# A change to a kernel

A Trainium2 kernel in raw Bass. Each change is traced through the code before it is run; then its result is given, and at the end why.

## The inputs

From the reference program:

~~~python
kernel_name = 'mk_prb_d4_jaxref_r8_578ae8'
~~~

The reference program's inputs, by name, type and shape:

~~~text
L0_attn_x: float32 [8, 512, 128]
L0_attn_Wq: float32 [128, 128]
L0_attn_bq: float32 [128]
L0_attn_Wk: float32 [128, 128]
L0_attn_bk: float32 [128]
L0_attn_Wv: float32 [128, 128]
L0_attn_bv: float32 [128]
L0_attn_temperature: float32 [16, 1, 1]
L0_ffn_w_gate: int32 [384, 128]
L0_ffn_w_up: int32 [384, 128]
L0_ffn_w_down: int32 [128, 384]
L1_attn_Wq: float32 [128, 128]
L1_attn_bq: float32 [128]
L1_attn_Wk: float32 [128, 128]
L1_attn_bk: float32 [128]
L1_attn_Wv: float32 [128, 128]
L1_attn_bv: float32 [128]
L1_attn_Wo: float32 [128, 128]
L1_attn_bo: float32 [128]
L1_ffn_r1_w: float32 [64, 134]
L1_ffn_r1_b: float32 [64]
L1_ffn_r2_w: float32 [32, 64]
L1_ffn_w_up: float32 [32, 512, 128]
L1_ffn_w_down: float32 [32, 128, 256]
L1_ffn_a_up: float32 [16, 256, 128]
L1_ffn_a_down: float32 [16, 128, 128]
L2_attn_Wq: float32 [128, 128]
L2_attn_Wk: float32 [128, 128]
L2_attn_Wv: float32 [128, 128]
L2_attn_Wm1: float32 [32, 128]
L2_attn_bm1: float32 [32]
L2_attn_Wm2: float32 [16, 32]
L2_attn_bm2: float32 [16]
L2_attn_Wproj: float32 [128, 128]
L2_attn_Wfc: float32 [512, 128]
L2_attn_Wcp: float32 [128, 512]
L2_ffn_w_g: float32 [8, 128]
L2_ffn_c_fc: float32 [8, 128, 512]
L2_ffn_c_proj: float32 [8, 512, 128]
L3_attn_Wq: float32 [128, 128]
L3_attn_Wk: float32 [128, 128]
L3_attn_Wv: float32 [128, 128]
L3_attn_Wb: float32 [128, 4]
L3_attn_conv_q_w: float32 [128, 4]
L3_attn_conv_k_w: float32 [128, 4]
L3_attn_conv_v_w: float32 [128, 4]
L3_attn_ms_w3: float32 [128, 3]
L3_attn_ms_w15: float32 [128, 15]
L3_attn_ms_w31: float32 [128, 31]
L3_attn_kernel_mix_w: float32 [96, 32]
L3_attn_channel_mixer_w: float32 [128, 128]
L3_attn_fusion_w1: float32 [140, 256]
L3_attn_fusion_b1: float32 [256]
L3_attn_fusion_w2: float32 [256, 12]
L3_attn_fusion_b2: float32 [12]
L3_attn_o_norm_w: float32 [32]
L3_attn_Wo: float32 [128, 128]
L3_ffn_v_first: float32 [4, 256, 128]
L3_ffn_capital_shares: float32 [3]
L3_ffn_ln1_w: float32 [128]
L3_ffn_ln1_b: float32 [128]
L3_ffn_ln2_w: float32 [128]
L3_ffn_ln2_b: float32 [128]
L3_ffn_Wr: float32 [128, 128]
L3_ffn_Wv: float32 [128, 128]
L3_ffn_Wo: float32 [128, 128]
L3_ffn_Ws: float32 [128, 128]
L3_ffn_K_rwkv: float32 [2, 128, 512]
L3_ffn_V_rwkv: float32 [2, 512, 128]
L3_ffn_conf_rwkv: float32 [2, 128]
L3_ffn_W1: float32 [128, 128]
L3_ffn_W2: float32 [128, 128]
L3_ffn_W3: float32 [128, 128]
L3_ffn_conf_trans: float32 [128]
L3_ffn_w_diff: float32 [128]
L3_ffn_W_aff: float32 [128, 3]
L3_ffn_W_bridge: float32 [128, 128]
~~~

## The kernel

This version passes the check below. Parts that the changes do not touch are left out, as marked.

~~~python
from contextlib import ExitStack
import numpy as np
import concourse.bass as bass
from concourse import mybir
F32 = mybir.dt.float32
I32 = mybir.dt.int32
U32 = mybir.dt.uint32
BF16 = mybir.dt.bfloat16
ALU = mybir.AluOpType
ACT = mybir.ActivationFunctionType
AX = mybir.AxisListType
NB, T, C = 8, 512, 128
R = T // 128
NTOK = NB * T
H0 = 16
HD = C // H0
# ... lines 17 to 20 left out
    def sb(self, name, shape, dt=F32):
        return self.ctx.enter_context(self.nc.sbuf_tensor(name, shape, dt))
    def ps(self, name, shape, dt=F32):
        return self.ctx.enter_context(self.nc.psum_tensor(name, shape, dt))
    def sem(self, name):
        self.sems.append(self.nc.alloc_semaphore(name))
        return self.sems[-1]
# ... lines 28 to 31 left out
def layer_norm(nc, g, tag, src, dst, dst_T, scale=1.0, bias=None):
    ctx = ExitStack()
    with ctx:
# ... lines 35 to 41 left out
        X = src[:].rearrange("p b r c -> p (b r) c")
        XN = dst[:].rearrange("p b r c -> p (b r) c")
        def bc(v):
            return v[:].unsqueeze(2).broadcast_to([128, NB * R, C])
        with nc.Block() as block:
            @block.vector
            def _(v):
                v.tensor_reduce(mean[:], X, AX.X, ALU.add)
# ... lines 50 to 56 left out
                v.tensor_reduce(rstd[:], square[:], AX.X, ALU.add)
# ... lines 58 to 60 left out
                v.reciprocal(mean[:], rstd[:])
# ... lines 62 to 64 left out
            def _(a):
                a.wait_ge(var_ready, 1)
                a.activation(rstd[:], rstd[:], ACT.Sqrt).then_inc(std_ready, 1)
                for b in range(NB):
                    a.wait_ge(turned, b + 1)
                    a.activation(dst_T[:, b].rearrange("c (p r) -> c r p", r=R),
                                 ps[:, b % 2].rearrange("c (r p) -> c r p", r=R), ACT.Identity, scale=scale,
                                 bias=0.0 if bias is None else bias).then_inc(copied, 1)
            @block.tensor
            def _(pe):
                pe.wait_ge(xn_ready, 1)
                for b in range(NB):
                    if b >= 2:
                        pe.wait_ge(copied, b - 1)
                    for r in range(R):
                        m = pe.transpose(ps[:, b % 2, r * 128:(r + 1) * 128], dst[:, b, r, :], g.ident[:])
                    m.then_inc(turned, 1)
TERMS = 6
LEFT_PART = (0, 0, 1, 0, 2, 1)
RIGHT_PART = (0, 1, 0, 2, 0, 1)
def split_parts(v, x, rest, parts):
    v.tensor_copy(parts[0], x)
    v.drain()
    v.tensor_tensor(rest, x, parts[0], ALU.subtract)
    v.drain()
    v.tensor_copy(parts[1], rest)
    v.drain()
    v.tensor_tensor(rest, rest, parts[1], ALU.subtract)
    v.drain()
    return v.tensor_copy(parts[2], rest)
def load_heads(sp, rows, dst, b, half, order, sem):
# ... lines 96 to 107 stand in the diff
            Wq, Wk, Wv = (k1.sb(f"a0_w{n}", [C, C]) for n in "qkv")
            bkv = k1.sb("a0_bkv", [128, 2, C])
            bq = k1.sb("a0_bq", [C, 1])
            temp = k1.sb("a0_temp", [128, 1])
            xb = k1.sb("a0_xb", [C, 2, T])
            KV = k1.sb("a0_KV", [128, 2, 2 * T])
            rest = k1.sb("a0_rest", [128, 2 * T])
            parts = k1.sb("a0_parts", [128, 2, 3, 2 * T], BF16)
# ... lines 116 to 121 stand in the diff
                    for t, src in ((Wq[:], w["L0_attn_Wq"]), (Wk[:], w["L0_attn_Wk"]), (Wv[:], w["L0_attn_Wv"]),
                                   (bkv[:, 0], w["L0_attn_bk"].unsqueeze(0).broadcast_to([128, C])),
                                   (bkv[:, 1], w["L0_attn_bv"].unsqueeze(0).broadcast_to([128, C])),
                                   (bq[:], w["L0_attn_bq"].unsqueeze(1)),
                                   (temp[:], w["L0_temp_rows"])):
                        sp.dma_start(t, src).then_inc(S["loaded"], 16)
# ... lines 128 to 138 stand in the diff
                    for s in range(2):
                        pool.tensor_copy(xb[:, s], g.XT[:, s]).then_inc(S["xb_ready"], 1)
                    with pool.Fori(0, NB // 2 - 1) as i:
                        for s in range(2):
                            pool.wait_ge(S["kv_read"], i * 2 + s + 1)
# ... lines 144 to 150 stand in the diff
                    pe.wait_ge(S["loaded"], 7 * 16)
                    with pe.Fori(0, NB // 2) as i:
                        for s in range(2):
                            pe.wait_ge(S["xb_ready"], i * 2 + s + 1)
                            xr = xb[:, s].rearrange("c (p r) -> c r p", r=R)
                            for n, W in enumerate((Wk, Wv)):
                                for r in range(R):
                                    pe.matmul(ps[s][:, n, r * C:(r + 1) * C], xr[:, r], W[:], start=True, stop=True)
                            pe.matmul(ps[s][:, 2], Wq[:], xb[:, s], start=True, stop=True).then_inc(S["projected"], 1)
                @block.scalar
                def _(a):
                    a.wait_ge(S["loaded"], 7 * 16)
                    with a.Fori(0, NB // 2) as i:
                        for s in range(2):
                            b = i * 2 + s
                            a.wait_ge(S["projected"], b + 1)
                            a.activation(QT[:, b], ps[s][:, 2].rearrange("c (p r) -> c r p", r=R), ACT.Identity,
                                         bias=bq[:]).then_inc(S["q_read"], 1)
                @block.vector
                def _(v):
                    v.wait_ge(S["loaded"], 7 * 16)
                    with v.Fori(0, NB // 2) as i:
                        for s in range(2):
                            b = i * 2 + s
                            v.drain()
                            v.wait_ge(S["projected"], b + 1)
                            for n in range(2):
                                m = v.tensor_tensor(KV[:, s, n * T:(n + 1) * T].rearrange("p (r c) -> p r c", r=R),
                                                ps[s][:, n].rearrange("p (r c) -> p r c", r=R),
                                                bkv[:, n].unsqueeze(1).broadcast_to([128, R, C]), ALU.add)
                            m.then_inc(S["kv_read"], 1)
                            v.drain()
                            v.tensor_scalar(KV[:, s, 0:T], KV[:, s, 0:T], temp[:], None, ALU.mult)
                            v.drain()
# ... lines 185 to 290 stand in the diff
    with ctx:
        k = Core(nc, ctx)
        wi = [k.sb(f"f0_wi{n}", [C, NH * 128], I32) for n in range(3)]
        wf = [k.sb(f"f0_wf{n}", [C, NH * 128]) for n in range(3)]
        sig = k.sb("f0_sig", [128, T])
        Hd = k.sb("f0_H", [128, NH, T])
        ps_g = k.ps("f0_g", [128, NH, T])
        ps_u = k.ps("f0_u", [128, NH, T])
        ps_o = k.ps("f0_o", [128, T])
        S = {n: g.sem(f"f0_{n}") for n in ("loaded", "weights", "gu", "sig", "h", "out", "added")}
        with nc.Block() as block:
            @block.sync
            def _(sp):
                for t, n in zip(wi, ("L0_wgT", "L0_wuT", "L0_wdT")):
                    sp.dma_start(t[:], w[n]).then_inc(S["loaded"], 16)
            @block.vector
            def _(v):
                v.wait_ge(S["loaded"], 48)
                for n in range(3):
                    v.tensor_copy(wf[n][:], wi[n][:])
# ... lines 311 to 314 left out
                with v.Fori(0, NB) as b:
# ... lines 316 to 323 left out
                    v.tensor_tensor(xb, xb, ps_o[:], ALU.add)
# ... lines 325 to 334 left out
            def _(pe):
                pe.wait_ge(S["weights"], 1)
                with pe.Fori(0, NB) as b:
# ... lines 338 to 342 left out
                    for r in range(R):
                        for m_ in range(NH):
                            m = pe.matmul(ps_o[:, r * C:(r + 1) * C], Hd[:, m_].rearrange("h (p r) -> h r p", r=R)[:, r],
                                          wf[2][:, m_ * 128:(m_ + 1) * 128], start=(m_ == 0), stop=(m_ == NH - 1))
                    m.then_inc(S["out"], 1)
def attention1(nc, g, w):
    SCALE = float(1.0 / np.sqrt(HD))
    HH = H0 // 2
    VW = 9 * HD
    KR = HD * TERMS
    VF = 656
    ctx = ExitStack()
    with ctx:
        k = Core(nc, ctx)
        rows_q, rows_k = (nc.dram_tensor(f"a1_rows_{n}", (NB, 3, 2, 64, T), BF16, kind="Internal").ap() for n in "qk")
        v_rows = nc.dram_tensor("a1_v_rows", (NB, 128, R, C), F32, kind="Internal").ap()
        max_rows = nc.dram_tensor("a1_max_rows", (3, H0 * R // 2, 128), BF16, kind="Internal").ap()
        c1 = ExitStack()
        with c1:
# ... lines 362 to 367 left out
            QK = k1.sb("a1_QK", [128, 2 * T])
            t2 = k1.sb("a1_t2", [128, 2 * T])
            parts = k1.sb("a1_parts", [128, 2, 3, 2 * T], BF16)
# ... lines 371 to 375 left out
            spilled = [g.sem(f"a1p_spilled{i}") for i in range(2)]
            with nc.Block() as block:
                @block.sync
                def _(sp):
                    for t, src in ((W, w["L1_W"]), (bqk, w["L1_bqk"]),
                                   (bv, w["L1_attn_bv"].unsqueeze(0).broadcast_to([128, C])), (trig, w["rope"])):
                        sp.dma_start(t[:], src).then_inc(S["loaded"], 16)
                    with sp.Fori(0, NB // 2) as i:
                        for s in range(2):
                            b = i * 2 + s
                            sp.wait_ge(S["parts_ready"], b + 1)
                            for n, rows in enumerate((rows_q, rows_k)):
                                sp.dma_start(rows[b].rearrange("t u p s -> (u p) t s"),
                                             parts[:, s, :, n * T:(n + 1) * T]).then_inc(spilled[s], 16)
                            sp.dma_start(v_rows[b], Vb[:, s]).then_inc(spilled[s], 16)
                    for s in range(2):
                        sp.wait_ge(spilled[s], NB // 2 * 48)
                @block.gpsimd
                def _(pool):
# ... lines 395 to 397 left out
                    with pool.Fori(0, NB // 2 - 1) as i:
# ... lines 399 to 401 left out
                        for s in range(2):
                            pool.wait_ge(spilled[s], i * 48 + 48)
# ... lines 404 to 424 left out
                def _(v):
                    v.wait_ge(S["loaded"], 4 * 16)
                    with v.Fori(0, NB // 2) as i:
                        for s in range(2):
# ... lines 429 to 440 left out
                            v.tensor_tensor(Vb[:, s], ps_v[s][:].rearrange("p (r c) -> p r c", r=R),
                                            bv[:].unsqueeze(1).broadcast_to([128, R, C]), ALU.add
                                            ).then_inc(S["v_read"], 1)
                            v.drain()
                            split_parts(v, QK[:], t2[:], [parts[:, s, n] for n in range(3)]
# ... lines 446 to 450 left out
        Qh, Kh = (k.sb(f"a1_{n}h", [128, H0, T], BF16) for n in "QK")
        Vb = k.sb("a1_V", [128, R, C])
        V1 = k.sb("a1_V1", [128, R, 2, VF])
        nmax = [k.sb(f"a1_nmax{i}", [128, HH, R]) for i in range(2)]
# ... lines 455 to 457 left out
        NE = 6
        E = k.sb("a1_E", [128, NE, 2, T])
        OZ = k.sb("a1_OZ", [VW, 2, T])
        rZ = k.sb("a1_rZ", [64, T])
        ps_s = [k.ps(f"a1_scores{i}", [128, 2, T]) for i in range(2)]
        ps_f = k.ps("a1_first", [128, 2, T])
        ps_o = k.ps("a1_out", [128, T])
        ps_p = k.ps("a1_proj", [128, T])
        S = {n: g.sem(f"a1_{n}") for n in (
            "loaded", "zeroed", "v_loaded", "v_ready", "first_scores", "max_ready", "max_turned", "max_split",
            "max_spilled", "max_moved", "scores_ready", "exp_ready", "used", "sum_ready", "spread", "out_read",
            "y_ready", "y_read")}
        head_sem = [g.sem(f"a1_heads{i}") for i in range(2)]
        NU = H0 * 2
        NHU = NU // 2
# ... lines 473 to 475 left out
        def wait(eng, sem, b, n):
            value = b + n
            if not isinstance(value, int) or value > 0:
                eng.wait_ge(sem, value)
        def batches(eng, body):
            body(0, False, True)
            with eng.Fori(1, NB - 1) as b:
                body(b, True, True)
            body(NB - 1, True, False)
        with nc.Block() as block:
            @block.sync
            def _(sp):
                sp.dma_start(bo[:], w["L1_attn_bo"].unsqueeze(0).broadcast_to([128, C])).then_inc(S["loaded"], 16)
                sp.dma_start(Wo[:], w["L1_Wo"]).then_inc(S["loaded"], 16)
                sp.dma_start(sel[64:VW], w["sum_spread"]).then_inc(S["loaded"], 16)
                sp.wait_ge(S["zeroed"], 1)
                for n in range(3):
                    sp.dma_start(Kh[KR + n:KR + n + 1], w["ones_row"]).then_inc(S["loaded"], 16)
                def load(b, half):
                    load_heads(sp, rows_q, Qh, b, half, LEFT_PART, head_sem[half])
                    load_heads(sp, rows_k, Kh, b, half, RIGHT_PART, head_sem[half])
                def max_to_rows(b, half):
# ... lines 498 to 501 left out
                    sp.dma_start(Qh[KR:KR + 3, 8 * half:8 * half + 8],
                                 max_rows.rearrange("n (h r) s -> n h (r s)", r=R)).then_inc(S["max_moved"], 16)
                load(0, 0)
                sp.dma_start(Vb[:], v_rows[0]).then_inc(S["v_loaded"], 16)
                load(0, 1)
                max_to_rows(0, 0)
                with sp.Fori(0, NB - 1) as b:
# ... lines 509 to 511 left out
                    sp.wait_ge(S["scores_ready"], b * NU + NHU)
                    load(b + 1, 0)
                    max_to_rows(b + 1, 0)
                    sp.wait_ge(S["scores_ready"], b * NU + NU)
                    load(b + 1, 1)
                max_to_rows(NB - 1, 1)
            @block.vector
            def _(v):
                v.memset(Qh[:], 0.0)
                v.memset(Kh[:], 0.0)
# ... lines 522 to 526 left out
                m.then_inc(S["zeroed"], 1)
                v.wait_ge(S["loaded"], NC_ * 16)
                def place_v(q):
                    for r in range(R):
                        m = v.tensor_copy(V1[:, r, q, 0:640].rearrange("p (h x) -> p h x", x=80)[:, :, 0:HD],
                                          Vb[:, r, 64 * q:64 * q + 64].rearrange("p (h i) -> p h i", i=HD))
                    m.then_inc(S["v_ready"], 1)
                def maxima(b, half):
                    for u in range(NHU):
                        h, rr = divmod(u, 2)
                        v.wait_ge(S["first_scores"], b * NU + half * NHU + u + 1)
                        v.tensor_reduce(nmax[half][:, h, 2 * rr:2 * rr + 2], ps_f[:], AX.X, ALU.max,
                                        negate=True).then_inc(S["max_ready"], 1)
# ... lines 540 to 544 left out
                def finish(b, half, more):
                    v.drain()
                    v.wait_ge(S["used"], b * NU + (half + 1) * NHU)
                    v.tensor_copy(OZ[:, half], ps_o[0:VW, :]).then_inc(S["sum_ready"], 1)
# ... lines 549 to 553 left out
                    v.reciprocal(rZ[:], ps_p[0:64, :])
                    v.drain()
                    v.tensor_tensor(OZ[0:64, half], OZ[0:64, half], rZ[:], ALU.mult).then_inc(S["out_read"], 1)
                def add_y(b):
                    v.wait_ge(S["y_ready"], b + 1)
                    xr = g.X[:, b]
                    v.tensor_tensor(xr, xr, ps_p[:].rearrange("p (r c) -> p r c", r=R), ALU.add).then_inc(S["y_read"], 1)
                    v.drain()
                    v.tensor_tensor(xr, xr, bo[:].unsqueeze(1).broadcast_to([128, R, C]), ALU.add)
# ... lines 563 to 566 left out
                def body(b, has_prev, has_next):
                    if has_prev:
                        add_y(b - 1)
                    maxima(b, 1)
                    finish(b, 0, has_next)
                    if has_next:
                        maxima(b + 1, 0)
                    finish(b, 1, has_next)
                    v.drain()
                batches(v, body)
                add_y(NB - 1)
            @block.scalar
            def _(a):
                def body(b, has_prev, has_next):
                    for u in range(NU):
                        a.wait_ge(S["scores_ready"], b * NU + u + 1)
                        wait(a, S["used"], b * NU, u - NE + 1)
                        a.activation(E[:, (u + 2 * (u // NHU)) % NE], ps_s[u % 2][:], ACT.Exp, scale=SCALE
                                     ).then_inc(S["exp_ready"], 1)
                batches(a, body)
            @block.tensor
            def _(pe):
                pe.wait_ge(S["loaded"], NC_ * 16)
                def first_scores(b, half, u):
                    h, rr = divmod(u, 2)
                    if u == 0:
                        pe.wait_ge(head_sem[half], b * (2 * TERMS * 16) + 2 * TERMS * 16)
                    wait(pe, S["max_ready"], b * NU, half * NHU + u)
                    for i in range(2):
                        r = 2 * rr + i
                        m = pe.matmul(ps_f[:, i], Qh[0:KR, half * HH + h, r * 128:(r + 1) * 128],
                                      Kh[0:KR, half * HH + h, :], start=True, stop=True)
                    m.then_inc(S["first_scores"], 1)
                def turn_max(b, half):
                    pe.wait_ge(S["max_ready"], b * NU + (half + 1) * NHU)
                    pe.matmul(ps_p[0:NM, 0:128], nmax[half][:].rearrange("p h r -> p (h r)"), g.ident[:],
                              start=True, stop=True).then_inc(S["max_turned"], 1)
                def scores(b, u):
                    h, rr = divmod(u, 2)
                    wait(pe, S["exp_ready"], b * NU, u - 1)
                    for i in range(2):
                        r = 2 * rr + i
                        m = pe.matmul(ps_s[u % 2][:, i], Kh[:, h, r * 128:(r + 1) * 128], Qh[:, h, :],
                                      start=True, stop=True)
                    m.then_inc(S["scores_ready"], 1)
                def outputs(b, u):
                    h, rr = divmod(u, 2)
                    q, hq = divmod(h, HH)
                    pe.wait_ge(S["exp_ready"], b * NU + u + 1)
                    if u % NHU == 0:
                        pe.wait_ge(S["v_ready"], b * 2 + q + 1)
                        wait(pe, S["sum_ready"], b * 2, q)
                    for i in range(2):
                        r = 2 * rr + i
                        m = pe.matmul(ps_o[0:VW, :], V1[:, r, q, hq * VW:(hq + 1) * VW],
                                      E[:, (u + 2 * (u // NHU)) % NE, i], start=(u % NHU == 0 and i == 0),
                                      stop=(u % NHU == NHU - 1 and i == 1))
                    m.then_inc(S["used"], 1)
# ... lines 625 to 639 left out
                def step(b, half, nb, nhalf, has_prev, has_next):
                    pe.wait_ge(S["max_moved"], b * 32 + half * 16 + 16)
                    for u in range(NHU + 2):
                        ahead = [2 * (u - FIRST_AT[0]), 2 * (u - FIRST_AT[0]) + 1] if has_next and u in FIRST_AT else []
                        if u < NHU:
                            scores(b, half * NHU + u)
# ... lines 646 to 662 left out
                def body(b, has_prev, has_next):
                    step(b, 0, b, 1, has_prev, True)
                    step(b, 1, b + 1, 0, has_prev, has_next)
                batches(pe, body)
                project(NB - 1)
def attention2(nc, g, w):
# ... lines 669 to 672 left out
    with ctx:
# ... lines 674 to 684 left out
        gate, keep, kv, state = (k.sb(f"a2_{n}", [128, 2, T]) for n in ("gate", "keep", "kv", "state"))
# ... lines 686 to 693 left out
        S = {n: g.sem(f"a2_{n}") for n in (
            "loaded", "hid_done", "hid_ready", "gate_done", "gate_ready", "k_done", "v_done", "q_done", "kv_ready",
            "state_ready", "summed", "yT_ready", "y_done", "y_ready", "ms_ready", "rms_ready", "yn_ready", "yn_turned",
            "ynT_ready", "fc_done", "fc_ready", "mlp_done", "mlp_read")}
        with nc.Block() as block:
# ... lines 699 to 753 left out
            def _(a):
                with a.Fori(0, NB) as b:
                    a.wait_ge(S["hid_done"], b + 1)
                    a.activation(hid[:], ps_t[0:32, :], ACT.Relu, bias=bm1[:]).then_inc(S["hid_ready"], 1)
# ... lines 758 to 778 left out
            def _(v):
                with v.Fori(0, NB) as b:
                    for t in range(NT):
# ... lines 782 to 786 left out
                        v.tensor_tensor(kv[:, s], kv[:, s], ps_v[:], ALU.mult).then_inc(S["kv_ready"], 1)
# ... lines 788 to 885 left out
def turn_rows(nc, g, tag, src, dst, E):
    ctx = ExitStack()
    with ctx:
# ... lines 889 to 892 left out
        with nc.Block() as block:
# ... lines 894 to 908 left out
            def _(a):
                with a.Fori(0, NB) as b:
                    a.wait_ge(turned, b + 1)
                    a.copy(dst[:, b].rearrange("e (p r) -> e r p", r=R),
                           ps[0:E, :].rearrange("e (r p) -> e r p", r=R)).then_inc(read, 1)
def ffn1(nc, g, w):
    NE, CAP = 32, int(1.25 * NTOK / 32)
    NS = NE * CAP
    HALF = CAP // 2
    ctx = ExitStack()
    with ctx:
# ... lines 920 to 933 left out
        with c1:
# ... lines 935 to 945 left out
            with nc.Block() as block:
# ... lines 947 to 985 left out
                def _(a):
# ... lines 987 to 990 left out
                    with a.Fori(0, NB) as b:
# ... lines 992 to 995 left out
                        a.activation(hT[:], ps_h[:], ACT.Gelu, bias=b1[:]).then_inc(S["h_ready"], 1)
# ... lines 997 to 1015 left out
        with c2:
# ... lines 1017 to 1020 left out
            with nc.Block() as block:
# ... lines 1022 to 1048 left out
                def _(a):
                    a.wait_ge(sub, 1)
                    a.activation(P[:], P[:], ACT.Exp).then_inc(ex, 1)
# ... lines 1052 to 1148 left out
        with c4:
# ... lines 1150 to 1165 left out
            with nc.Block() as block:
                @block.sync
                def _(sp):
                    rows = g.slots1.rearrange("(e p two) c -> e p two c", p=HALF, two=2)
                    def load(e, s):
                        sp.dma_start(xe[:, s], rows[e]).then_inc(loaded[s], 16)
                        sp.dma_start(up[:, s, 0:4], w["L1_up"][e]).then_inc(loaded[s], 16)
                        sp.dma_start(down[:, s, 0:2], w["L1_down"][e]).then_inc(loaded[s], 16)
# ... lines 1174 to 1246 left out
def ffn2(nc, g, w):
    NE, CAP = 8, int(1.25 * NTOK * 2 / 8)
# ... lines 1249 to 1251 left out
    with ctx:
# ... lines 1253 to 1263 left out
        with c1:
# ... lines 1265 to 1268 left out
            S = {n: g.sem(f"f2_{n}") for n in ("loaded", "xb_ready", "logits", "gap_ready", "exp_ready")}
            with nc.Block() as block:
                @block.sync
                def _(sp):
                    sp.dma_start(wg[:], w["L2_wg"]).then_inc(S["loaded"], 16)
                    sp.dma_start(rev[:], w["rev32"][:, 32 - NE:32]).then_inc(S["loaded"], 16)
                @block.vector
                def _(v):
# ... lines 1277 to 1284 left out
                    v.wait_ge(S["exp_ready"], 1)
# ... lines 1286 to 1293 left out
                def _(a):
                    a.wait_ge(S["gap_ready"], 1)
                    a.activation(q[:], q[:], ACT.Exp).then_inc(S["exp_ready"], 1)
# ... lines 1297 to 1353 left out
        with c4:
# ... lines 1355 to 1377 left out
            with nc.Block() as block:
                @block.sync
                def _(sp):
                    def load(t, s):
                        sp.dma_start(xe[:, s].rearrange("p h c -> p (h c)"), in_rows[t]).then_inc(xl[s], 16)
# ... lines 1383 to 1392 left out
                def _(pool):
                    def load(e, s):
                        pool.dma_start(up[:, s], w["L2_ffn_c_fc"][e]).then_inc(wl[s], 16)
                        pool.dma_start(down[:, s], w["L2_proj"][e]).then_inc(wl[s], 16)
# ... lines 1397 to 1473 left out
def ffn3(nc, g, w):
# ... lines 1475 to 1477 left out
    with ctx:
# ... lines 1479 to 1489 left out
        with c1:
            k1 = Core(nc, c1)
            rows = k1.sb("f3_rows", [128, NB, R, C])
# ... lines 1493 to 1495 left out
            ps_r, ps_v, ps_s, ps_2, ps_o = (k1.ps(f"f3_ps_{n}", [128, T]) for n in "rvs2o")
            S = {n: g.sem(f"f3_{n}") for n in ("loaded", "rvs_done", "r_ready", "st_ready", "s2_done", "sg_ready",
                                               "p_ready", "o_done", "o_read")}
            with nc.Block() as block:
# ... lines 1500 to 1503 left out
                def _(pe):
                    pe.wait_ge(S["loaded"], 16)
                    with pe.Fori(0, NB) as b:
# ... lines 1507 to 1509 left out
                        pe.matmul(ps_s[:], W[:, 3], x, start=True, stop=True).then_inc(S["rvs_done"], 1)
# ... lines 1511 to 1519 left out
                def _(a):
                    with a.Fori(0, NB) as b:
                        a.wait_ge(S["rvs_done"], b + 1)
                        a.activation(rg[:], ps_r[:], ACT.Sigmoid).then_inc(S["r_ready"], 1)
                        a.copy(st[:], ps_s[:]).then_inc(S["st_ready"], 1)
# ... lines 1525 to 1647 left out
def attention3(nc, g, w):
    H, D, CH = 4, 32, 32
    NC = T // CH
# ... lines 1651 to 1654 left out
    with ctx:
# ... lines 1656 to 1659 left out
        spill = {n: nc.dram_tensor(f"a3_spill_{n}", (NB, 128, T), F32, kind="Internal").ap() for n in ("q", "k", "vb", "kb", "o")}
# ... lines 1661 to 1663 left out
        with c1:
# ... lines 1665 to 1680 left out
            spilled = [g.sem(f"a3a_spilled{i}") for i in range(2)]
            with nc.Block() as block:
                @block.sync
                def _(sp):
                    for t, n in ((W, "L3_Wqkvb"), (cw, "L3_cw"), (low, "L3_low"), (hm, "L3_hm"), (ones_h, "L3_ones_h")):
                        sp.dma_start(t[:], w[n]).then_inc(S["loaded"], 16)
                    with sp.Fori(0, NB) as b:
                        sp.wait_ge(S["k_ready"], b + 1)
                        for n, src in (("q", y[:, 0]), ("k", y[:, 1]), ("vb", vb[:]), ("kb", kb[:])):
                            sp.dma_start(spill[n][b], src).then_inc(spilled[0], 16)
                        sp.wait_ge(S["A_ready"], b + 1)
                        sp.dma_start(mats.rearrange("(b g p) c h e -> b (p c) g (h e)", b=NB, p=4)[b], A[:]
                                     ).then_inc(spilled[1], 16)
                    sp.wait_ge(spilled[0], NB * 64)
                    sp.wait_ge(spilled[1], NB * 16)
# ... lines 1696 to 1713 left out
                def _(a):
                    with a.Fori(0, NB) as b:
# ... lines 1716 to 1724 left out
                        a.activation(nrm[:], ps_n[:], ACT.Sqrt, bias=small[:]).then_inc(S["roots_ready"], 1)
# ... lines 1726 to 1768 left out
                def _(pool):
                    pool.sem_inc(S["free"], 1)
                    with pool.Fori(0, NB) as b:
                        pool.wait_ge(spilled[0], b * 64 + 64)
                        pool.wait_ge(spilled[1], b * 16 + 16)
# ... lines 1774 to 1815 left out
        with c3:
# ... lines 1817 to 1831 left out
            ps_c, ps_k, ps_o = (k3.ps(f"a3_ps_{n}", [128, NC, D]) for n in "cko")
            S = {n: g.sem(f"a3c_{n}") for n in ("const", "loaded", "used", "big_ready", "u_done", "u_ready", "w_done",
                                                "l_done", "w_read", "l_read", "wS_done", "u2_ready", "kU_done",
                                                "S_ready", "o_done", "oT_ready", "stored", "oT_free")}
            with nc.Block() as block:
                @block.sync
                def _(sp):
                    sp.dma_start(incl[:], w["L3_incl"]).then_inc(S["const"], 16)
                    def load(b):
                        for t, n in ((q, "q"), (kk, "k"), (vb, "vb"), (kb, "kb")):
                            sp.dma_start(t[:], spill[n][b]).then_inc(S["loaded"], 16)
                        for h in range(H):
                            sp.dma_start(inv[32 * h:32 * h + 32], invs[b, h].rearrange("n c e -> c n e")
                                         ).then_inc(S["loaded"], 16)
# ... lines 1846 to 1939 left out
        with c4:
# ... lines 1941 to 1961 left out
            ps_s, ps_y = k4.ps("a3_ps_s", [C, T]), k4.ps("a3_ps_y", [128, T])
# ... lines 1963 to 1965 left out
            with nc.Block() as block:
# ... lines 1967 to 1975 left out
                def _(pe):
# ... lines 1977 to 2002 left out
                    def norm_sums(b):
                        pe.wait_ge(S["sq_ready"], b + 1)
                        pe.matmul(ps_s[:], ones_h[:], o2[:], start=True, stop=True).then_inc(S["s_done"], 1)
# ... lines 2006 to 2024 left out
                def _(a):
                    with a.Fori(0, NB) as b:
# ... lines 2027 to 2033 left out
                        a.activation(lg[:], lg[:], ACT.Exp).then_inc(S["exp_ready"], 1)
                        a.wait_ge(S["s_done"], b + 1)
                        a.activation(o2[:], ps_s[:], ACT.Sqrt, scale=1.0 / D, bias=eps[:]).then_inc(S["root_ready"], 1)
                        a.wait_ge(S["o_ready"], b + 1)
                @block.vector
                def _(v):
# ... lines 2040 to 2057 left out
                    with v.Fori(0, NB) as b:
# ... lines 2059 to 2072 left out
                        v.wait_ge(S["exp_ready"], b + 1)
# ... lines 2074 to 2094 left out
def build(nc, w, out):
    ctx = ExitStack()
    with ctx:
        g = Core(nc, ctx)
        g.X = g.sb("X", [128, NB, R, C])
# ... lines 2100 to 2102 left out
        g.slots1 = nc.dram_tensor("slots1", (5120, C), F32, kind="Internal").ap()
# ... lines 2104 to 2106 left out
        zeroed = g.sem("zeroed")
# ... lines 2108 to 2110 left out
        with nc.Block() as block:
            @block.vector
            def _(v):
                v.memset(zeros[:], 0.0).then_inc(zeroed, 1)
            @block.sync
            def _(sp):
                sp.wait_ge(zeroed, 1)
                for rows in (g.slots1, g.slots2):
                    flat = rows.rearrange("(p n) c -> p (n c)", p=128)
                    for i in range(flat.shape[1] // 1280):
                        sp.dma_start(flat[:, i * 1280:(i + 1) * 1280], zeros[:]).then_inc(zeroed, 16)
                sp.wait_ge(zeroed, 1 + 16 * 12)
# ... lines 2123 to 2149 left out
def layout(inputs):
# ... lines 2151 to 2187 left out
    part = np.arange(128)
# ... lines 2189 to 2243 left out
~~~

## The check

Each version is built for the chip and then run in the instruction-level simulator with its race detector on. The run must end, and the outputs must be finite and agree with the reference within bounds. A version can fail by a data race, a semaphore race, a deadlock, NaN or inf, wrong values, a read of memory that it has not written, or a refusal by the build. The simulator fills memory that was never written with NaN and refuses most reads of bytes that still belong to an earlier tile. The race detector takes semaphore waits and drains, with what follows from them, as order. Queue order serves between TensorE's matmuls and transposes, except in the row-tile case below; on another engine it does not order a compute instruction's write after an earlier compute instruction's read, whatever the distance. It also counts as data races, when nothing orders them, two engines on one PSUM bank and 32-partition quadrant, reads included; two matmuls from different row tiles of one tiling mode into one bank and quadrant; and two Pool instructions in which different Q7 cores both read or both write the same 16 partitions, the cores being counted from each operand's start partition. A wait on an engine's compute instruction covers its earlier compute instructions. Most reads of SBUF or PSUM bytes last written under another tensor's name are refused, padding included.

## Change 1, to the kernel above

~~~diff
--- before.py
+++ after.py
@@ -96,12 +96,24 @@
     for t in range(TERMS):
         sp.dma_start(dst[HD * t:HD * t + HD, 8 * half:8 * half + 8],
                      rows[b, order[t], half].rearrange("(h i) s -> i h s", i=HD)).then_inc(sem, 16)
+LEFT_COPIES = ((0, 0, 3), (1, 3, 2), (2, 5, 1))
+RIGHT_RUNS = ((0, 0, 3), (0, 3, 2), (0, 5, 1))
+def spill_left(sp, rows, parts, sem):
+    for part, t, n in LEFT_COPIES:
+        sp.dma_start(rows[:, t:t + n], parts[:, part].unsqueeze(1).broadcast_to([128, n, T])).then_inc(sem, 16)
+def spill_right(sp, rows, parts, sem):
+    for part, t, n in RIGHT_RUNS:
+        sp.dma_start(rows[:, t:t + n], parts[:, part:part + n]).then_inc(sem, 16)
+def load_rows(eng, rows, dst, sem):
+    for x in range(2):
+        eng.dma_start(dst[64 * x:64 * x + HD * TERMS],
+                      rows.rearrange("(x p d) t s -> x (d t) p s", x=2, d=HD)[x]).then_inc(sem, 16)
 def attention0(nc, g, w):
     ctx = ExitStack()
     with ctx:
         k = Core(nc, ctx)
         QT = k.sb("a0_QT", [C, NB, R, 128])
-        rows_k, rows_v = (nc.dram_tensor(f"a0_rows_{n}", (NB, 3, 2, 64, T), BF16, kind="Internal").ap() for n in "kv")
+        rows_k, rows_v = (nc.dram_tensor(f"a0_rows_{n}", (NB, 128, TERMS, T), BF16, kind="Internal").ap() for n in "kv")
         c1 = ExitStack()
         with c1:
             k1 = Core(nc, c1)
@@ -116,6 +128,7 @@
             ps = [k1.ps(f"a0_proj{i}", [128, 3, T]) for i in range(2)]
             S = {n: g.sem(f"a0p_{n}") for n in ("loaded", "xb_ready", "projected", "kv_read", "q_read", "parts_ready", "free")}
             spilled = [g.sem(f"a0p_spilled{i}") for i in range(2)]
+            NSP = 2 * 3 * 16
             with nc.Block() as block:
                 @block.sync
                 def _(sp):
@@ -128,11 +141,10 @@
                     with sp.Fori(0, NB // 2) as i:
                         for s in range(2):
                             sp.wait_ge(S["parts_ready"], i * 2 + s + 1)
-                            for n, rows in enumerate((rows_k, rows_v)):
-                                sp.dma_start(rows[i * 2 + s].rearrange("t u p s -> (u p) t s"),
-                                             parts[:, s, :, n * T:(n + 1) * T]).then_inc(spilled[s], 16)
+                            spill_left(sp, rows_k[i * 2 + s], parts[:, s, :, 0:T], spilled[s])
+                            spill_right(sp, rows_v[i * 2 + s], parts[:, s, :, T:2 * T], spilled[s])
                     for s in range(2):
-                        sp.wait_ge(spilled[s], NB * 16)
+                        sp.wait_ge(spilled[s], NB // 2 * NSP)
                 @block.gpsimd
                 def _(pool):
                     pool.sem_inc(S["free"], 2)
@@ -144,7 +156,7 @@
                             pool.wait_ge(S["q_read"], i * 2 + s + 1)
                             pool.tensor_copy(xb[:, s], g.XT[:, i * 2 + s + 2]).then_inc(S["xb_ready"], 1)
                         for s in range(2):
-                            pool.wait_ge(spilled[s], i * 32 + 32)
+                            pool.wait_ge(spilled[s], i * NSP + NSP)
                             pool.sem_inc(S["free"], 1)
                 @block.tensor
                 def _(pe):
@@ -185,106 +197,128 @@
                             v.wait_ge(S["free"], b + 1)
                             split_parts(v, KV[:, s], rest[:], [parts[:, s, n] for n in range(3)]
                                         ).then_inc(S["parts_ready"], 1)
-        NU = H0 * 2
-        NE = 6
-        LAG = 3
-        Kh, Vh = (k.sb(f"a0_{n}h", [128, H0, T], BF16) for n in "KV")
-        QS = k.sb("a0_QS", [C, R, H0 * 136])
+        NU = H0 * R // 2
+        NRD = NU // 4
+        NE = 16
+        KR = HD * TERMS
+        Kh, Vh = (k.sb(f"a0_{n}h", [128, 2, 8, T], BF16) for n in "KV")
+        QS = k.sb("a0_QS", [C, R, 4 * 128])
         E = k.sb("a0_E", [128, NE, 2, T])
-        nmax, Z, rZ = (k.sb(f"a0_{n}", [128, H0, R]) for n in ("nmax", "Z", "rZ"))
+        nmax, Z, rZ = (k.sb(f"a0_{n}", [128, 2, 2, 2, 2]) for n in ("nmax", "Z", "rZ"))
         ps_s = [k.ps(f"a0_scores{i}", [128, 2, T]) for i in range(3)]
         ps_o = [k.ps(f"a0_out{i}", [128, T]) for i in range(2)]
         S = {n: g.sem(f"a0_{n}") for n in (
-            "zeroed", "scores_ready", "max_ready", "exp_ready", "scale_ready", "used")}
-        head_sem = [g.sem(f"a0_heads{i}") for i in range(2)]
+            "zeroed", "scores_ready", "max_ready", "exp_ready", "scale_ready", "used", "added")}
+        rows_sem = [g.sem(f"a0_rows{i}") for i in range(2)]
+        def unit(u):
+            rd, n = divmod(u, 4)
+            i, rr = divmod(rd, 2)
+            r1, q = divmod(n, 2)
+            return rd, i, 2 * rr + r1, r1, q
+        def batches(eng, body):
+            body(0, 0, False)
+            body(1, 1, True)
+            with eng.Fori(1, NB // 2) as i:
+                for s in range(2):
+                    body(i * 2 + s, s, True)
         with nc.Block() as block:
             @block.sync
             def _(sp):
-                sp.wait_ge(S["zeroed"], 1)
-                def load(b, half):
-                    load_heads(sp, rows_k, Kh, b, half, LEFT_PART, head_sem[half])
-                    load_heads(sp, rows_v, Vh, b, half, RIGHT_PART, head_sem[half])
+                def load(b, s):
+                    load_rows(sp, rows_k[b], Kh[:, s], rows_sem[s])
+                    load_rows(sp, rows_v[b], Vh[:, s], rows_sem[s])
                 load(0, 0)
-                load(0, 1)
-                with sp.Fori(0, NB - 1) as b:
-                    for half in range(2):
-                        sp.wait_ge(S["scores_ready"], b * NU + (half + 1) * (NU // 2))
-                        load(b + 1, half)
+                load(1, 1)
+                with sp.Fori(0, NB // 2 - 1) as i:
+                    for s in range(2):
+                        sp.wait_ge(S["scores_ready"], (i * 2 + s) * NU + NU)
+                        load(i * 2 + s + 2, s)
             @block.vector
             def _(v):
-                v.memset(Kh[:], 0.0)
-                v.memset(Vh[:], 0.0)
+                v.memset(QS[:], 0.0)
                 v.drain()
-                v.memset(QS[:], 0.0).then_inc(S["zeroed"], 1)
-                with v.Fori(0, NB // 2) as i:
-                    for s in range(2):
-                        b = i * 2 + s
-                        v.drain()
-                        def row_max(u):
-                            h, half = divmod(u, 2)
-                            v.wait_ge(S["scores_ready"], b * NU + u + 1)
-                            v.tensor_reduce(nmax[:, h, 2 * half:2 * half + 2], ps_s[u % 3][:], AX.X, ALU.max,
-                                            negate=True).then_inc(S["max_ready"], 1)
-                        def scale_q(u):
-                            h, half = divmod(u, 2)
-                            rr = slice(2 * half, 2 * half + 2)
-                            v.wait_ge(S["exp_ready"], b * NU + u + 1)
-                            v.reciprocal(rZ[:, h, rr], Z[:, h, rr])
-                            v.drain()
-                            qs = QS[:].rearrange("c r (h x) -> c r h x", x=136)[:, rr, h, 0:HD]
-                            v.tensor_tensor(qs, QT[:, b, rr, HD * h:HD * h + HD],
-                                            rZ[:, h, rr].unsqueeze(2).broadcast_to([C, 2, HD]),
-                                            ALU.mult).then_inc(S["scale_ready"], 1)
-                        for u in range(NU + 2):
-                            if u < NU:
-                                row_max(u)
-                            if u >= 2:
-                                scale_q(u - 2)
-                        v.wait_ge(S["used"], b * NU + NU)
-                        xr = g.X[:, b].rearrange("p r c -> p (r c)")
-                        v.tensor_tensor(xr, xr, ps_o[s][:], ALU.add)
+                def row_max(b, u):
+                    rd, i, r, r1, q = unit(u)
+                    v.wait_ge(S["scores_ready"], b * NU + u + 1)
+                    v.tensor_reduce(nmax[:, rd % 2, r1, :, q], ps_s[u % 3][:], AX.X, ALU.max,
+                                    negate=True).then_inc(S["max_ready"], 1)
+                def scale_q(b, rd):
+                    i, rr = divmod(rd, 2)
+                    v.wait_ge(S["exp_ready"], b * NU + rd * 4 + 4)
+                    v.reciprocal(rZ[:, rd % 2], Z[:, rd % 2])
+                    v.drain()
+                    qs = QS[:, 2 * rr:2 * rr + 2].rearrange("c r (j y) -> c r j y", j=4)[:, :, :, 40 * i:40 * i + HD]
+                    qt = QT[:, b, 2 * rr:2 * rr + 2].rearrange("c r (j y) -> c r j y", j=4)[:, :, :, HD * i:HD * i + HD]
+                    v.tensor_tensor(qs, qt, rZ[:, rd % 2].rearrange("c r x q -> c r (x q)").unsqueeze(3).broadcast_to(
+                        [C, 2, 4, HD]), ALU.mult).then_inc(S["scale_ready"], 1)
+                def add_out(b, s):
+                    v.wait_ge(S["used"], b * NRD + NRD)
+                    xr = g.X[:, b].rearrange("p r c -> p (r c)")
+                    v.tensor_tensor(xr, xr, ps_o[s][:], ALU.add).then_inc(S["added"], 1)
+                def body(b, s, has_prev):
+                    for u in range(NU):
+                        row_max(b, u)
+                        if u == 2 and has_prev:
+                            scale_q(b - 1, NRD - 1)
+                        if u % 4 == 2 and u > 4:
+                            scale_q(b, u // 4 - 1)
+                        if u == 9 and has_prev:
+                            add_out(b - 1, 1 - s)
+                batches(v, body)
+                scale_q(NB - 1, NRD - 1)
+                add_out(NB - 1, 1)
             @block.scalar
             def _(a):
-                with a.Fori(0, NB) as b:
+                def body(b, s, has_prev):
                     for u in range(NU):
-                        h, half = divmod(u, 2)
+                        rd, i, r, r1, q = unit(u)
                         a.wait_ge(S["max_ready"], b * NU + u + 1)
-                        if u >= NE:
-                            a.wait_ge(S["used"], b * NU + u - NE + 1)
-                        for i in range(2):
-                            r = 2 * half + i
-                            m = a.activation(E[:, u % NE, i], ps_s[u % 3][:, i], ACT.Exp, bias=nmax[:, h, r:r + 1],
-                                             accum_out=Z[:, h, r:r + 1])
+                        if u % 4 == 0 and (has_prev or rd >= 4):
+                            a.wait_ge(S["used"], b * NRD + rd - 3)
+                        for x in range(2):
+                            m = a.activation(E[:, u % NE, x], ps_s[u % 3][:, x], ACT.Exp,
+                                             bias=nmax[:, rd % 2, r1, x, q:q + 1], accum_out=Z[:, rd % 2, r1, x, q:q + 1])
                         m.then_inc(S["exp_ready"], 1)
+                batches(a, body)
             @block.tensor
             def _(pe):
-                with pe.Fori(0, NB // 2) as i:
-                    for s in range(2):
-                        b = i * 2 + s
-                        def scores(u):
-                            h, half = divmod(u, 2)
-                            if u % (NU // 2) == 0:
-                                pe.wait_ge(head_sem[u // (NU // 2)], b * (2 * TERMS * 16) + 2 * TERMS * 16)
-                            if u >= 3:
-                                pe.wait_ge(S["exp_ready"], b * NU + u - 2)
-                            for j in range(2):
-                                r = 2 * half + j
-                                m = pe.matmul(ps_s[u % 3][:, j], Kh[:, h, r * 128:(r + 1) * 128], Vh[:, h, :],
-                                              start=True, stop=True)
-                            m.then_inc(S["scores_ready"], 1)
-                        def outputs(u):
-                            h, half = divmod(u, 2)
-                            pe.wait_ge(S["scale_ready"], b * NU + u + 1)
-                            for j in range(2):
-                                r = 2 * half + j
-                                m = pe.matmul(ps_o[s][:], QS[:, r, h * 128:(h + 1) * 128], E[:, u % NE, j],
-                                              start=(u == 0 and j == 0), stop=(u == NU - 1 and j == 1))
-                            m.then_inc(S["used"], 1)
-                        for u in range(NU + LAG):
-                            if u < NU:
-                                scores(u)
-                            if u >= LAG:
-                                outputs(u - LAG)
+                def scores(b, s, u, has_prev):
+                    rd, i, r, r1, q = unit(u)
+                    if u == 0:
+                        pe.wait_ge(rows_sem[s], (b - s) * 32 + 64)
+                    if has_prev or u >= 3:
+                        pe.wait_ge(S["exp_ready"], b * NU + u - 2)
+                    for x in range(2):
+                        m = pe.matmul(ps_s[u % 3][:, x], Kh[64 * x:64 * x + KR, s, i + 4 * q, r * 128:(r + 1) * 128],
+                                      Vh[64 * x:64 * x + KR, s, i + 4 * q, :], start=True, stop=True)
+                    m.then_inc(S["scores_ready"], 1)
+                def outputs(b, s, rd, r1):
+                    i, rr = divmod(rd, 2)
+                    r = 2 * rr + r1
+                    if r1 == 0:
+                        pe.wait_ge(S["scale_ready"], b * NRD + rd + 1)
+                    for j in range(4):
+                        x, q = divmod(j, 2)
+                        m = pe.matmul(ps_o[s][32 * j:32 * j + 32, :], QS[:, r, 128 * j + 32 * i:128 * j + 32 * i + 32],
+                                      E[:, (rd * 4 + r1 * 2 + q) % NE, x],
+                                      start=(i == 0 and r == 0), stop=(i == 3 and r == R - 1))
+                    if r1 == 1:
+                        m.then_inc(S["used"], 1)
+                def body(b, s, has_prev):
+                    for u in range(NU):
+                        scores(b, s, u, has_prev)
+                        rd = u // 4
+                        if u % 4 in (0, 2):
+                            if rd >= 2:
+                                if rd == 2 and u % 4 == 0 and has_prev:
+                                    pe.wait_ge(S["added"], b - 1)
+                                outputs(b, s, rd - 2, u % 4 // 2)
+                            elif has_prev:
+                                outputs(b - 1, 1 - s, NRD + rd - 2, u % 4 // 2)
+                batches(pe, body)
+                for rd in (NRD - 2, NRD - 1):
+                    for r1 in range(2):
+                        outputs(NB - 1, 1, rd, r1)
 def ffn0(nc, g, w):
     NH = 3
     ctx = ExitStack()
~~~

### Trace

1. The diff, in order.
 - Helpers: `LEFT_COPIES`, `RIGHT_RUNS`, `spill_left`, `spill_right`, `load_rows`. DRAM `rows_k`, `rows_v` become (NB, 128, 6, T).
 - Projection block: six DMAs per batch on `spilled[s]`, with `NSP` = 96 in the pool and sync waits.
 - Buffers: `Kh`/`Vh` [128,2,8,T] BF16, `QS` [128,4,512], `E` with 16 slots, `nmax`/`Z`/`rZ` [128,2,2,2,2]. PSUM unchanged: three two-bank `ps_s`, two `ps_o`.
 - Semaphores: `added` new, `rows_sem` for `head_sem`, `zeroed` left without users.
 - Sync, vector, scalar and tensor bodies: batches run on without a gap, outputs two rounds late.

2. Do the split terms still pair correctly? Left copies give t = 0..5 the parts 0,0,0,1,1,2; right runs give 0,1,2,0,1,0. The pairs are 00,01,02,10,11,20, the same set as the old `LEFT_PART`/`RIGHT_PART`. The broadcast is on the DMA source, and each destination element is named once. All six terms are covered: 0-2, 3-4, 5.

3. Do the spill counts agree? Three left plus three right DMAs give 6*16 = 96 = `NSP`. The pool waits 96, 192, 288; sync's final wait is 4*96 = 384. Vector's trip 2 needs `free` >= 3, which follows `spilled[0]` >= 96, so no later spill shares an unfinished count. The parts are rewritten only after landing.

4. Does `load_rows` address the right heads? The source "(x p d) t s -> x (d t) p s" has d stride 6T and t stride T, so (d t) merges into 48 rows of stride T. Destination partitions are 64x..64x+47, stepped through dim 0. Head 8x+p lands at `Kh[64x:64x+48, s, p]`. Matmuls read only those 48 rows, so removing the memsets of `Kh` leaves no unwritten byte read. Four DMAs per load make 64; the wait `(b - s) * 32 + 64` gives 64, 64, 128, 128. `load(i*2+s+2, s)` waits for all 32 `scores_ready` of the batch in that slot, so the overwrite follows the reads.

5. Are the outputs placed correctly? Unit u gives rd, i, r, q; the heads are 8x+4q+i, with j = 2x+q, so head 4j+i. `QS` offset 128j+40i lies in block 128j+32i at offset 8i, so the output row is 32j+8i, the head's place. The rest of each block is zero from `memset`, drained. E slot `(rd*4+r1*2+q)%16` matches u. `start` fires at i=0, r=0 once for each j; each j is its own 32-partition quadrant, and the Trainium skill's PSUM page says zero regions are per bank and quadrant, so the four groups do not clear each other. Stop falls at rd 7, r1 1.

6. Row tiles: x=0 contracts partitions 0-47 and x=1 partitions 64-111, into `[:, 0]` and `[:, 1]`, two different 2 KiB banks. Bank x always meets row tile x, so no bank gets writes from two row tiles.

7. Is E reuse safe? Exp at rd 4 waits `used` >= 8b+1, so round 0 of that batch has been read. At rd 0 with a previous batch it waits 8b-3, so previous rounds 0..4 are read; slots 0-3 were last used by round 4. Safe. The same chain gives scale_q(b,0) its order after outputs(b-1,0) on `QS`.

8. `ps_o[s]` reuse: at u=8 PE waits `added` >= b-1, which is the sum for batch b-2, same s. At b=1 this is a wait for 0, which is met at once; how the builder treats a zero wait is not printed. Deadlock check: vector's scale_q(b-1,7) runs at u=2, PE needs it at u=4; add_out at u=9 needs outputs finished at PE's u=6. PE's u=8 asks only for the sum before. Nothing circular.

9. Is `ps_s` reuse safe? The tensor wait is `if has_prev or u >= 3: pe.wait_ge(S["exp_ready"], b * NU + u - 2)` and the buffer is `ps_s[u % 3]`. Inside a batch, unit u=3 waits 32b+1: exp of unit 0 done, and unit 0 held buffer 0. Middle: u=17 waits 32b+15, so exp 14 is done, and 14%3 = 2 = 17%3. This holds.

10. Across the batch edge the rule counts three units back in a running index, but the buffer index restarts, and NU = 32 is not a multiple of 3. At b=1, u=0: buffer 0. The previous users are unit 29 in buffer 2, unit 30 in buffer 0, unit 31 in buffer 1. The wait is 32-2 = 30, so exps 0..29 are done. Buffer 0 was last filled by unit 30, whose exp raises the count to 31. So `scores(1, 1, 0, True)` may overwrite buffer 0 before exp 30 has read it. At u=1 the wait is 31, while buffer 1 belongs to unit 31, needing 32. At u=2 the wait is 32 and buffer 2 belongs to unit 29: safe.

11. Can another PE wait close it? Just before, PE issued scores 31 (waiting exp_ready 29) and at u=30 outputs of rd 5, r1 1, with no wait; its `scale_ready` wait at u=28 asks for round 5, hence exps up to unit 23. The `rows_sem[1]` wait asks for a load issued at the start. None reaches exp 30. Vector's `row_max(0, 30)` is not covered either: `exp_ready` >= 30 implies only `max_ready` >= 30, that is units 0..29. Could ScalarE be ahead by chance? Exp 30 follows exp 29 on its queue, so once the wait passes at 30, exp 30 is still to complete. The old code escaped this edge because the trailing `outputs` of each batch waited for `scale_ready` of the last unit before the next `scores(0)`; that drain was removed.

12. Weighing. The certain fault is a TensorE write to `ps_s[0]` at b=1, u=0, unordered with the VectorE maximum and ScalarE exponent of unit 30 on the same banks, and it repeats at every batch edge. The skill's PSUM page counts two engines on one bank and quadrant as a collision even for reads. Wrong values would be the consequence, but the detector meets the access first. The zero wait in step 8 is a lesser, unsettled chance of a refusal. Forecast: a data race on `ps_s` at the first batch edge.

Verdict before the run: it fails with a data race (chance of passing: 4 in 100).

### Result

The version produced NaN or inf.

~~~text
NonfiniteError: dt.float32@a0_scores0_set:[[1024, 128], [1, 512]]_acted has 19 nonfinite elements, 0.02899169921875%
~~~

## Trying a fix

Step 10 found it: `a0_scores0` is `ps_s[0]`, refilled at a batch edge before exponent 30. Its 512-column half then likely meets unit 30's maximum, so 19 exponents overflow. A repair must raise the first two waits by one; renumbering buffers would touch three engines.

~~~diff
--- before.py
+++ after.py
@@ -288,5 +288,5 @@
                         pe.wait_ge(rows_sem[s], (b - s) * 32 + 64)
                     if has_prev or u >= 3:
-                        pe.wait_ge(S["exp_ready"], b * NU + u - 2)
+                        pe.wait_ge(S["exp_ready"], b * NU + (u - 1 if u < 2 else u - 2))
                     for x in range(2):
                         m = pe.matmul(ps_s[u % 3][:, x], Kh[64 * x:64 * x + KR, s, i + 4 * q, r * 128:(r + 1) * 128],
~~~

At b=1 the waits become 31, 32 and 32, so units 30, 31 and 29 have been read from buffers 0, 1 and 2; each exponent follows its own maximum, which orders VectorE too. Exponents 30 and 31 need only `used` for round 3, issued long before, so no deadlock arises. The zero wait on `added` evidently built. A race elsewhere that the overflow hid is the remaining risk, and a small one. Chance of passing: 88 in 100.

The patched version passed the check.

The pass confirms that raising the first two waits of a batch with a predecessor cures the overflow; it was not run on a chip. The overlap of those two score units with exponents 30 and 31 goes, which was never safe. One correction: the forecast's "need only `used` for round 3" leaves out `a.wait_ge(S["max_ready"], b * NU + u + 1)`; those maxima depend on nothing in the next batch, so no deadlock follows.

## Why change 1 failed

The rule is that a refill waits for the buffer's own last reader; the code's `ps_s[u % 3]` with `NU` = 32 decides the distance, two units back at u=0 and u=1. A chip could give wrong values too (not run): the Trainium skill's PSUM page says TensorE writing a bank and quadrant that ScalarE reads at once raises `PSUM_COLLISION` and mostly spoils the read.

The trace in hindsight. Steps 9 to 11 reach the real cause, and their counts hold. The answer in step 11 about ScalarE being ahead by chance is too strong: the wait is for at least 30, so exponent 30 may already be done when it passes, but nothing orders it there. Step 12 went wrong: "Wrong values would be the consequence, but the detector meets the access first". Its second half was not checked.

Nothing printed says that the race detector reports before a nonfinite value does. Step 10 also stopped at the overwrite. Carrying the value on through `ACT.Exp, bias=nmax[:, rd % 2, r1, x, q:q + 1]` shows a bias that need no longer match the scores read. The subtracted maximum then no longer bounds the exponent's argument at zero, so inf was a direct consequence to weigh against a reported data race. The unordered accesses of step 12 are real; only the symptom met first was misjudged.

Step 8 left the wait `pe.wait_ge(S["added"], b - 1)` at b=1 as a possible refusal. The patched version keeps that line and passed, so the build accepts a wait for 0.

To carry over. When a per-batch drain is removed and batches run on, recompute each rotating buffer's previous user across the edge if the unit count is not a multiple of the buffer count. Then carry the overwritten value through its reader, since an exponent with a stale maximum can overflow.
